# A change to a kernel

A Trainium2 kernel in raw Bass. Each change is traced through the code before it is run; then its result is given, and at the end why.

## The inputs

From the reference program:

~~~python
kernel_name = 'mk_recurrent_d2_jaxref_r8_6c4351'
~~~

The reference program's inputs, by name, type and shape:

~~~text
L0_attn_x: float32 [16, 512, 128]
L0_attn_x_proj_w: float32 [64, 128]
L0_attn_dt_proj_w: float32 [128, 32]
L0_attn_dt_proj_b: float32 [128]
L0_attn_A_log: float32 [128, 16]
L0_attn_D: float32 [128]
L0_attn_x_proj_b_w: float32 [64, 128]
L0_attn_dt_proj_b_w: float32 [128, 32]
L0_attn_dt_proj_b_b: float32 [128]
L0_attn_A_b_log: float32 [128, 16]
L0_attn_D_b: float32 [128]
L0_ffn_router_w: float32 [128, 8]
L0_ffn_w1: float32 [128, 512]
L0_ffn_b1: float32 [512]
L0_ffn_w2: float32 [512, 128]
L0_ffn_b2: float32 [128]
L1_attn_W_in: float32 [384, 128]
L1_attn_W_zxbcdt: float32 [772, 128]
L1_attn_conv_w: float32 [512, 4]
L1_attn_conv_b: float32 [512]
L1_attn_dt_bias: float32 [4]
L1_attn_A_log: float32 [4]
L1_attn_D_param: float32 [4]
L1_attn_norm_pre_w: float32 [128]
L1_attn_norm_gated_w: float32 [256]
L1_attn_W_out: float32 [128, 256]
L1_ffn_wqkv: float32 [2, 128, 1536]
L1_ffn_q_scale: float32 [2, 64]
L1_ffn_k_scale: float32 [2, 64]
L1_ffn_wo: float32 [2, 512, 128]
L1_ffn_ln_g: float32 [2, 128]
L1_ffn_ln_b: float32 [2, 128]
L1_ffn_w1: float32 [2, 128, 682]
L1_ffn_b1: float32 [2, 682]
L1_ffn_w2: float32 [2, 341, 128]
L1_ffn_b2: float32 [2, 128]
~~~

## The kernel

This version passes the check below. Parts that the changes do not touch are left out, as marked.

~~~python
from contextlib import ExitStack
import numpy as np
import concourse.bass as bass
from concourse import mybir
F32 = mybir.dt.float32
BF16 = mybir.dt.bfloat16
I32 = mybir.dt.int32
ALU = mybir.AluOpType
ACT = mybir.ActivationFunctionType
AX = mybir.AxisListType
NB, T, D = 16, 512, 128
P = 128
NT = T // P
NS, RK = 16, 32
FH = 512
NE = 8
HM, PM, DI = 4, 64, 256
TAPS = 4
HA, DH, INNER = 8, 64, 512
WIN = 64
HID = 341
HT = [(0, 128), (128, 128), (256, HID - 256)]
NL = 2
EPS = 1e-5
MASKED = -1e30
WIDTHS = [("wdelta", 2 * RK), ("wbc", 2 * 96), ("dtw", D), ("dtb", 2), ("Dfb", 2), ("b1", 4), ("b2", 1),
          ("alog", 2 * NS), ("router", NE), ("w1", FH), ("w2", 4 * D),
          ("mwq", D), ("mwqr", D), ("mwz", DI), ("mwc", 512), ("mwdt", HM), ("convb", 4), ("mD", 2),
          ("npre", 1), ("ngate", 2), ("wout", 2 * D)]
for _l in range(NL):
    WIDTHS += [(f"wq{_l}", INNER), (f"wqr{_l}", INNER), (f"wk{_l}", INNER), (f"wkr{_l}", INNER),
               (f"wv{_l}", INNER), (f"wo{_l}", 4 * D), (f"w1_{_l}", 2 * HID), (f"w2_{_l}", 3 * D),
               (f"fb1_{_l}", 6), (f"fb2_{_l}", 1), (f"lg{_l}", 1), (f"lb{_l}", 1), (f"qs{_l}", 4)]
CWIDTHS = [("ident", P), ("tri", P), ("lastrow", P), ("headsum", 2), ("selbase", 32),
           ("mcos", T), ("msin", T)]
TABLES = ("cosq", "sinq", "cosk", "sink")
def offsets(widths):
    at, out = 0, {}
    for name, n in widths:
        out[name] = (at, n)
        at += n
    return out, at
WOFF, WCOLS = offsets(WIDTHS)
COFF, CCOLS = offsets(CWIDTHS)
A_JOBS = ([("xT", "a_xT", 1), ("mean", "a_xc", 1), ("var", "a_ln", 1), ("dlow", "a_dlow", 1),
           ("bc0", "a_bcr", 1), ("bc1", "a_bcr", 2), ("z0", "a_zrel", 1), ("z1", "a_zrel", 2), ("router", "a_rd", 1)]
          + [(f"up{m}", "a_h1", m + 1) for m in range(4)] + [("rbc", "a_rbc", 1)]
          + [job for k in range(2 * NS) for job in ((f"B{k}", "a_bx", k + 1), (f"C{k}", "a_Cs", k + 1))])
B_JOBS = ([("mean", "m_xc", 1), ("var", "m_ln", 1), ("mq", "m_t1", 1), ("mqr", "m_t2", 1), ("mss", "m_qln", 1)]
          + [(f"cx{t}", "m_xs", t + 1) for t in range(4)] + [(f"mz{t}", "m_sz", t + 1) for t in range(2)]
          + [("mdt", "m_dtz", 1), ("acs", "m_acs", 1), ("acl", "m_dlast", 1), ("ab0", "m_ld", 1)]
          + [(f"ab{q}", "m_ea", q) for q in range(1, NT)]
          + [("G", "m_G", 1), ("bt", "m_bt", 1), ("xt0", "m_xdt", 1), ("xt1", "m_xdt", 2)]
          + [(f"st{q}", "m_st", q + 1) for q in range(NT - 1)]
          + [("y0", "m_y2", 1), ("y1", "m_y2", 2), ("yss", "m_yln", 1), ("mo", "m_sm1", 1)])
UNITS = [(q, g) for q in range(NT) for g in range(HA // 2)]
NU = len(UNITS)
LAG_T, LAG_V = 2, 3
for _l in range(NL):
    for _m in range(4):
        B_JOBS += [(f"{_k}{_l}{_m}", _s, 4 * _l + _m + 1)
                   for _k, _s in (("q", "t_qc"), ("qr", "t_qr"), ("k", "t_kc"), ("kr", "t_kr"))]
    B_JOBS += [(f"nrm{_l}", "t_nrm", _l + 1)] + [(f"v{_l}{_q}", "t_v", 4 * _l + _q + 1) for _q in range(NT)]
    B_JOBS += [(f"vh{_l}{_q}", "t_vh", 3 * _l + _q) for _q in range(1, NT)]
    B_JOBS += [(f"rk{_l}{_m}", "t_k", 4 * _l + _m + 1) for _m in range(4)]
    for _n in range(NU + LAG_V + 1):
        if _n < NU:
            B_JOBS += [(f"S{_l}_{_n}", "t_P", NU * _l + _n + 1)]
        if LAG_T <= _n < NU + LAG_T:
            B_JOBS += [(f"PT{_l}_{_n - LAG_T}", "t_PT", NU * _l + _n - LAG_T + 1)]
        if _n > LAG_V and (_n - LAG_V) % 4 == 0:
            B_JOBS += [(f"oT{_l}{(_n - LAG_V) // 4 - 1}", "t_oT", 4 * _l + (_n - LAG_V) // 4)]
    B_JOBS += [(f"wo{_l}", "f_xa", _l + 1), (f"lmean{_l}", "f_xc", _l + 1), (f"lvar{_l}", "f_ln", _l + 1)]
    for _m in range(3):
        B_JOBS += [(f"fg{_l}{_m}", "f_gl", 3 * _l + _m + 1), (f"fa{_l}{_m}", "f_ha", 3 * _l + _m + 1)]
    B_JOBS += [(f"fd{_l}", "f_y", _l + 1)]
B_JOBS += [("xo", "xo", 1)]
SCAN = 9
A_END = SCAN + 2 * NS
A_SLOTS = A_END + 1
LAYER = 16
UNIT = 8
UNITS_END = UNIT + NU + LAG_V + 1
LAYER_SLOTS = UNITS_END + 5
B_END = LAYER + NL * LAYER_SLOTS
B_SLOTS = B_END + 2
PER = dict(load=16, store=16, a_mid=2, a_bch=2, a_bcr=2, a_zabs=2, a_zrel=2, a_top=4, a_h1=4, a_down=4,
           a_dA=2 * NS, a_Cs=2 * NS, a_bx=2 * NS, a_h=2 * NS, a_hc=2 * NS, a_yacc=2 * NS,
           m_xs=4, m_sz=2, m_ea=3, m_ld=4, m_L=4, m_M=4, m_Ce=3, m_xdt=2, m_sttmp=2, m_st=3, m_y2=2, m_y3=2,
           m_ysq=2, t_xs=2 * NL, f_xs=2 * NL, t_nrm=NL, t_clip=NL, t_rqk=NL, t_rq8=NL, t_vh=3 * NL, t_vo=3 * NL, t_S0=NU * NL,
           t_max=NU * NL, t_bias=NU * NL, t_P=NU * NL, t_PT=NU * NL, t_O=NU * NL, f_gl=3 * NL, f_ha=3 * NL)
for _s in ("t_qc", "t_qr", "t_kc", "t_kr", "t_qsq", "t_ksq", "t_q", "t_ksum", "t_k", "t_v", "t_rinv", "t_on", "t_oT"):
    PER[_s] = 4 * NL
for _s in ("f_xa", "f_xc", "f_sq", "f_ln", "f_r", "f_xr", "f_hn", "f_y"):
    PER[_s] = NL
def build(nc, x, wpack, cpack, mask, tables, taps, rowpack, out):
    ctx = ExitStack()
    with ctx:
        def sb(name, shape, dt=F32):
            return ctx.enter_context(nc.sbuf_tensor(name, [P] + shape, dt))
        sems = {}
        def sem(name):
            if name not in sems:
                sems[name] = ctx.enter_context(nc.semaphore(name))
            return sems[name]
        def step(name, i, k=None):
            per = PER.get(name, 1)
            return sem(name), i * per + (per if k is None else k)
        def later(i):
            return not isinstance(i, int) or i > 0
        def before(name, i, k=None):
            per = PER.get(name, 1)
            return sem(name), i * per + ((per if k is None else k) - per)
        banks = [ctx.enter_context(nc.psum_tensor(f"bank{b}", [P, 512], F32)) for b in range(8)]
        y_acc, o_acc = banks[2], banks[7]
        rings = {"A": (banks[0:2], A_JOBS), "B": (banks[3:7], B_JOBS)}
        def place(ring, job):
            bs, jobs = rings[ring]
            n = [j[0] for j in jobs].index(job)
            b = n % len(bs)
            return bs[b], b, n // len(bs), len(range(b, len(jobs), len(bs)))
        def bank(ring, job):
            return place(ring, job)[0]
        def reader(ring, job):
            bs, jobs = rings[ring]
            n = [j[0] for j in jobs].index(job)
            if n >= len(bs):
                return jobs[n - len(bs)], False
            return jobs[n + (len(jobs) - 1 - n) // len(bs) * len(bs)], True
        def used(ring, job, i):
            return later(i) or not reader(ring, job)[1]
        def vacant(ring, job, i):
            (_, name, k), earlier = reader(ring, job)
            return before(name, i, k) if earlier else step(name, i, k)
        def full(ring, job):
            return sem(f"{ring}bank{place(ring, job)[1]}_full")
        def filled(ring, job, i):
            _, b, k, per = place(ring, job)
            return sem(f"{ring}bank{b}_full"), i * per + k + 1
        W = sb("W", [WCOLS])
        C = sb("C", [CCOLS])
        def w(name, a=0, b=None, rows=slice(0, P)):
            at, n = WOFF[name]
            return W[rows, at + a:at + (n if b is None else b)]
        def c(name, a=0, b=None, rows=slice(0, P)):
            at, n = COFF[name]
            return C[rows, at + a:at + (n if b is None else b)]
        ident = c("ident")
        rows_b = sb("rows_b", [2 * 16])
# ... lines 150 to 154 left out
        mask16 = sb("mask16", [384], BF16)
        sel16 = sb("sel16", [32], BF16)
        neg_a = sb("neg_a", [2 * NS])
        dsum = sb("dsum", [1])
        wz_f, wdt_f = w("mwz"), w("mwdt")
# ... lines 160 to 163 left out
        x_tok = sb("x_tok", [NT, D])
        xT = sb("xT", [T])
        xc = sb("xc", [T])
        xsq = sb("xsq", [T])
        xn = sb("xn", [T])
        dlow = sb("dlow", [T])
        parts = sb("parts", [2, T], BF16)
        rt = sb("rt", [4, NT, NE])
        rs = sb("rs", [6, NT])
        rw = sb("rw", [NT, 2])
        gate = sb("gate", [T])
        delta = sb("delta", [2, T])
        u = sb("u", [2, T])
        zmask = u[:, :, :].bitcast(I32)
        x1 = sb("x1", [T])
        dA, Cs, bx, hst, hc = [sb(name, [2, T]) for name in ("dA", "Cs", "bx", "hst", "hc")]
        ez, zrel, zp, h1, bcr = dA, Cs, bx, hst, hc
        rstd, fo, ys, rbc = xsq, xc, xsq, dlow
        x1b = sb("x1b", [T])
        xn2 = sb("xn2", [T])
        rsB = sb("rsB", [T])
        xs0 = sb("xs0", [T + 1])
        hpad = sb("hpad", [T + 3])
        mq = sb("mq", [T])
        dtk = sb("dtk", [10, 16])
        dtm = sb("dtm", [16], I32)
        dt = sb("dt", [16])
        dta = sb("dta", [16])
        acs = sb("acs", [16])
        dlast = sb("dlast", [16])
        decay = sb("decay", [16])
        etot = sb("etot", [16])
        sm = sb("sm", [T])
        tmp1 = sb("tmp1", [2, T])
        tmp2 = sb("tmp2", [2, T])
        nrm = sb("nrm", [3, 64])
        rq8 = sb("rq8", [32])
# ... lines 201 to 211 left out
        PT = sb("PT", [2, 384])
        on = sb("on", [2, INNER])
# ... lines 214 to 229 left out
        alog_row = rows_b[:, 16:32]
        def over(ap, n):
            return ap.unsqueeze(2).to_broadcast([ap.shape[0], ap.shape[1], n])
        def each(ap, n):
            return ap.unsqueeze(1).to_broadcast([ap.shape[0], n, ap.shape[1]])
        def wait_alone(e, name, i, k=None):
            per = PER.get(name, 1)
            value = i * per + (per if k is None else k)
            if not isinstance(i, int):
                value = e.snap(value)
            e.wait_ge(sem("setup"), SETUP)
            e.wait_ge(sem(name), value)
        x_v = x.rearrange("b (q p) d -> b p q d", p=P)
        out_v = out.rearrange("b (q p) d -> b p q d", p=P)
        def share(stage):
            at = [next(stage)]
            def upto(slot):
                while at[0] <= slot:
                    at[0] = next(stage, B_SLOTS)
            return upto
        def both(stage_a, stage_b):
            a, b = share(stage_a), share(stage_b)
            for slot in range(B_SLOTS):
                b(slot)
                a((slot + 1) * A_SLOTS // B_SLOTS - 1)
        def alone(stage):
            share(stage)(B_SLOTS - 1)
        def run(e, stage_a, stage_b):
            alone(stage_a(0))
            both(stage_a(1), stage_b(0))
            with e.Fori(2, NB) as i:
                both(stage_a(i), stage_b(e.snap(i - 1)))
            alone(stage_b(NB - 1))
        block = ctx.enter_context(nc.Block())
        @block.sync
        def _(sp):
            sp.dma_start(W[:, :], wpack).then_inc(sem("weights"), 16)
            sp.dma_start(C[:, :], cpack).then_inc(sem("consts"), 16)
            sp.dma_start(Pm[:, 0, :], mask).then_inc(sem("mask"), 16)
            for l in range(NL):
                sp.dma_start(rot[:, l], tables.rearrange("n p t -> p n t")).then_inc(sem("tables"), 16)
            sp.dma_start(wc_f[:, :, :], taps.partition_broadcast(P)).then_inc(sem("taps"), 16)
            sp.dma_start(rows_b[:, :], rowpack.partition_broadcast(P)).then_inc(sem("rows"), 16)
            def stage_a(i):
                yield 0
                if later(i):
                    sp.wait_ge(*before("a_xT", i))
                src = x_v[i] if isinstance(i, int) else x_v[bass.ds(i, 1)].rearrange("b p q d -> (b p) q d")
                sp.dma_start(x_tok[:, :, :], src).then_inc(sem("load"), 16)
            def stage_b(i):
                yield B_END + 1
                sp.wait_ge(*step("xo", i))
                dst = out_v[i] if isinstance(i, int) else out_v[bass.ds(i, 1)].rearrange("b p q d -> (b p) q d")
                sp.dma_start(dst, xo[:, :].rearrange("p (q d) -> p q d", q=NT)).then_inc(sem("store"), 16)
            run(sp, stage_a, stage_b)
            sp.wait_ge(sem("store"), NB * 16)
        @block.tensor
        def _(pe):
            mm = nc.tensor.matmul
            pe.wait_ge(sem("setup"), SETUP)
            def stage_a(i):
                pe.wait_ge(*step("load", i))
                if used("A", "xT", i):
                    pe.wait_ge(*vacant("A", "xT", i))
                b = bank("A", "xT")
                for q in range(NT):
                    last = nc.tensor.transpose(b[:, q * P:(q + 1) * P], x_tok[:, q, :], ident)
                last.then_inc(full("A", "xT"), 1)
# ... lines 298 to 307 left out
                b = bank("A", "var")
                mm(b[:, :], inv128[:, :], xsq[:, :], start=True, stop=True).then_inc(full("A", "var"), 1)
                yield 3
                pe.wait_ge(*step("a_xn", i))
                if used("A", "dlow", i):
                    pe.wait_ge(*vacant("A", "dlow", i))
# ... lines 314 to 335 left out
                def down(m):
                    pe.wait_ge(*step("a_h1", i, m + 1))
                    if m == 0:
                        if later(i):
                            pe.wait_ge(*before("a_y", i))
                    mm(y_acc[:, :], w("w2", m * D, m * D + D), h1[:, m % 2, :], start=(m == 0), stop=(m == 3))\
                        .then_inc(sem("a_down"), 1)
# ... lines 343 to 356 left out
                if used("A", "rbc", i):
                    pe.wait_ge(*vacant("A", "rbc", i))
                b = bank("A", "rbc")
                for q in range(NT):
                    last = mm(b[:, q * P:(q + 1) * P], rs[:, 5, q:q + 1].to_broadcast([P, P]), ident,
                              start=True, stop=True)
                last.then_inc(full("A", "rbc"), 1)
                def accumulate(k):
                    pe.wait_ge(*step("a_hc", i, k + 1))
                    if k == 0:
                        pe.wait_ge(*step("a_fo", i))
                    mm(y_acc[:, :], ident, hc[:, k % 2, :], start=(k == 0), stop=(k == 2 * NS - 1))\
                        .then_inc(sem("a_yacc"), 1)
                yield SCAN
                pe.wait_ge(*step("a_parts", i))
                for k in range(2 * NS):
                    yield SCAN + k
                    d, s = k // NS, k % NS
                    for name, o in (("B", 0), ("C", NS)):
                        if used("A", f"{name}{k}", i):
                            pe.wait_ge(*vacant("A", f"{name}{k}", i))
                        b = bank("A", f"{name}{k}")
                        mm(b[:, :], sel16[0:96, o + s:o + s + 1].to_broadcast([96, P]), parts[0:96, d, :], start=True, stop=True)\
                            .then_inc(full("A", f"{name}{k}"), 1)
                    if k >= 2:
                        accumulate(k - 2)
                yield A_END
                accumulate(2 * NS - 2)
                accumulate(2 * NS - 1)
            def norm_sum(ring, job, i, weights, rhs):
                if used(ring, job, i):
                    pe.wait_ge(*vacant(ring, job, i))
                b = bank(ring, job)
                mm(b[:, :], weights, rhs, start=True, stop=True).then_inc(full(ring, job), 1)
            def stage_b(i):
                pe.wait_ge(*step("m_x1b", i))
                norm_sum("B", "mean", i, inv128[:, :], x1b[:, :])
                yield 1
                pe.wait_ge(*step("m_xsq", i))
                norm_sum("B", "var", i, inv128[:, :], tmp2[:, 0, :])
                yield 2
                pe.wait_ge(*step("m_xn", i))
# ... lines 399 to 435 left out
                for q in range(NT):
# ... lines 437 to 440 left out
                    for h in range(HM):
                        n = q * HM + h
                        last = mm(b[:, h * P:(h + 1) * P], acs[:, n:n + 1].to_broadcast([P, P]), ident,
                                  start=True, stop=True)
                    last.then_inc(full("B", f"ab{q}"), 1)
# ... lines 446 to 502 left out
                for l in range(NL):
# ... lines 504 to 554 left out
                    def scores(n, hh):
# ... lines 556 to 575 left out
                        if q > 0:
                            last = mm(b[:, prev:prev + WIN], qk[r, 0, g, qs], qk[r, 1, g, q * P - WIN:q * P],
                                      start=False, stop=True, skip_group_check=True)
                        last.then_inc(full("B", f"S{l}_{n}") if hh else sem("t_S0"), 1)
                    def turn(n):
                        q, g = UNITS[n]
                        pe.wait_ge(*step("t_P", i, NU * l + n + 1))
                        if used("B", f"PT{l}_{n}", i):
                            pe.wait_ge(*vacant("B", f"PT{l}_{n}", i))
                        b = bank("B", f"PT{l}_{n}")
                        for m in range(2 if q == 0 else 3):
                            last = nc.tensor.transpose(b[:, m * P:(m + 1) * P], Pm[:, n % 3, m * P:(m + 1) * P], ident)
                        last.then_inc(full("B", f"PT{l}_{n}"), 1)
# ... lines 589 to 649 left out
                    for m, (at, n) in enumerate(HT):
                        for kind, o in (("fg", HID), ("fa", 0)):
                            if used("B", f"{kind}{l}{m}", i):
                                pe.wait_ge(*vacant("B", f"{kind}{l}{m}", i))
                            b = bank("B", f"{kind}{l}{m}")
                            mm(b[0:n, :], w(f"w1_{l}", o + at, o + at + n), tmp1[:, 1, :], start=True, stop=True)\
                                .then_inc(full("B", f"{kind}{l}{m}"), 1)
                    yield at_l + UNITS_END + 4
                    if used("B", f"fd{l}", i):
# ... lines 659 to 675 left out
        def _(act):
# ... lines 677 to 679 left out
            def shifted(dst, src, name, after, i, k):
                act.wait_ge(*step(after, i, k))
                nc.scalar.copy(dst[0:64, 0:T], src[0:64, :]).then_inc(sem(name), 1)
                nc.scalar.copy(dst[64:P, 1:T + 1], src[64:P, :]).then_inc(sem(name), 1)
            f(neg_a[:, :], w("alog"), ACT.Exp).then_inc(sem("expA"), 1)
            f(neg_am[:, :], alog_row, ACT.Exp).then_inc(sem("expA"), 1)
            act.wait_ge(sem("setup"), SETUP)
            def stage_a(i):
                act.wait_ge(*filled("A", "xT", i))
                b = bank("A", "xT")
                if later(i):
                    act.wait_ge(*before("a_x1", i))
                nc.scalar.copy(xT[:, :], b[:, :]).then_inc(sem("a_xT"), 1)
                yield 1
                act.wait_ge(*step("a_xc", i))
                f(xsq[:, :], xc[:, :], ACT.Square).then_inc(sem("a_xsq"), 1)
                yield 2
                act.wait_ge(*filled("A", "var", i))
                b = bank("A", "var")
                f(xsq[:, :], b[:, :], ACT.Ln, bias=col_eps[:, 0:1]).then_inc(sem("a_ln"), 1)
                act.wait_ge(*step("a_ln", i))
                f(rstd[:, :], xsq[:, :], ACT.Exp, scale=-0.5).then_inc(sem("a_rstd"), 1)
                yield 3
                act.wait_ge(*filled("A", "dlow", i))
                b = bank("A", "dlow")
                nc.scalar.copy(dlow[0:64, :], b[0:64, :]).then_inc(sem("a_dlow"), 1)
                for d in range(2):
                    act.wait_ge(*filled("A", f"bc{d}", i))
                    b = bank("A", f"bc{d}")
                    nc.scalar.copy(parts[0:96, d, :], b[0:96, :]).then_inc(sem("a_bch"), 1)
                yield 4
                for d in range(2):
                    act.wait_ge(*filled("A", f"z{d}", i))
                    b = bank("A", f"z{d}")
                    f(ez[:, d, :], b[:, :], ACT.Abs, bias=w("dtb", d, d + 1)).then_inc(sem("a_zabs"), 1)
                    f(zrel[:, d, :], b[:, :], ACT.Relu, bias=w("dtb", d, d + 1)).then_inc(sem("a_zrel"), 1)
                yield 5
                act.wait_ge(*step("a_zabs", i))
                f(ez[:, :, :], ez[:, :, :], ACT.Exp, scale=-1.0).then_inc(sem("a_ez"), 1)
                act.wait_ge(*step("a_ez", i))
                f(delta[:, :, :], ez[:, :, :], ACT.Ln, bias=col_one[:, 0:1]).then_inc(sem("a_lz"), 1)
                act.wait_ge(*step("a_rd", i))
                f(rt[:, 1], rt[:, 0], ACT.Exp).then_inc(sem("a_re"), 1)
                for m in range(4):
                    yield 5 + m // 2
                    act.wait_ge(*filled("A", f"up{m}", i))
                    b = bank("A", f"up{m}")
                    if m >= 2:
                        act.wait_ge(*step("a_down", i, m - 1))
                    f(h1[:, m % 2, :], b[:, :], ACT.Gelu_apprx_tanh, bias=w("b1", m, m + 1)).then_inc(sem("a_h1"), 1)
                yield 7
                act.wait_ge(*filled("A", "rbc", i))
                b = bank("A", "rbc")
                nc.scalar.copy(rbc[:, :], b[:, :]).then_inc(sem("a_rbc"), 1)
                yield 8
                act.wait_ge(*step("a_fo", i))
                f(gate[:, :], fo[:, :], ACT.Silu).then_inc(sem("a_gate"), 1)
                yield SCAN
                act.wait_ge(*step("a_delta", i))
                for k in range(2 * NS):
                    yield SCAN + k
                    if k >= 2:
                        act.wait_ge(*step("a_h", i, k - 1))
                    f(dA[:, k % 2, :], delta[:, k // NS, :], ACT.Exp, scale=neg_a[:, k:k + 1])\
                        .then_inc(sem("a_dA"), 1)
                    act.wait_ge(*filled("A", f"C{k}", i))
                    b = bank("A", f"C{k}")
                    if k >= 2:
                        act.wait_ge(*step("a_hc", i, k - 1))
                    nc.scalar.copy(Cs[:, k % 2, :], b[:, :]).then_inc(sem("a_Cs"), 1)
            def stage_b(i):
                act.wait_ge(*step("a_x1", i))
                if later(i):
                    act.wait_ge(*before("x2", i))
                nc.scalar.copy(x1b[:, :], x1[:, :]).then_inc(sem("m_x1b"), 1)
                act.wait_ge(*step("m_xc", i))
                f(tmp2[:, 0, :], tmp1[:, 0, :], ACT.Square).then_inc(sem("m_xsq"), 1)
                yield 1
                act.wait_ge(*filled("B", "var", i))
                b = bank("B", "var")
                f(rsB[:, :], b[:, :], ACT.Ln, bias=col_eps[:, 0:1]).then_inc(sem("m_ln"), 1)
                act.wait_ge(*step("m_ln", i))
                f(rsB[:, :], rsB[:, :], ACT.Exp, scale=-0.5).then_inc(sem("m_r"), 1)
                yield 2
                shifted(xs0, xn2, "t_xs", "m_xn", i, 1)
                act.wait_ge(*step("m_q", i))
                f(tmp2[:, 0, :], mq[:, :], ACT.Square).then_inc(sem("m_qsq"), 1)
                yield 3
# ... lines 768 to 804 left out
                b = bank("B", "bt")
                nc.scalar.copy(btok[:, :, :], b[:, :].rearrange("p (q n) -> p q n", q=NT)).then_inc(sem("m_bt"), 1)
                yield 14
                for g in range(2):
# ... lines 809 to 816 left out
                for l in range(NL):
                    at_l = LAYER + l * LAYER_SLOTS
                    for m in range(4):
                        yield at_l + m
                        for kind, (job, done) in enumerate((("q", "t_qsq"), ("k", "t_ksq"))):
                            act.wait_ge(*filled("B", f"{job}{l}{m}", i))
                            b = bank("B", f"{job}{l}{m}")
                            f(sqk[:, kind, m, :], b[:, :], ACT.Square).then_inc(sem(done), 1)
                    yield at_l + 4
                    act.wait_ge(*filled("B", f"nrm{l}", i))
                    b = bank("B", f"nrm{l}")
                    f(nrm[:, 0, :], b[:, 0:64], ACT.Sqrt).then_inc(sem("t_nrm"), 1)
                    for q in range(NT):
                        yield at_l + 4 + q // 2
                        act.wait_ge(*filled("B", f"v{l}{q}", i))
                        b = bank("B", f"v{l}{q}")
                        nc.scalar.copy(vt[:, q, :], b[:, :]).then_inc(sem("t_v"), 1)
                    for q in range(1, NT):
                        yield at_l + 5 + q // 2
# ... lines 836 to 840 left out
                        act.wait_ge(*step("t_v", i, 4 * l + q))
                        nc.scalar.copy(vbd[WIN:P, q - 1, :, DH:P], odd).then_inc(sem("t_vo"), 1)
                    for n in range(NU + LAG_V + 1):
                        yield at_l + UNIT + n
# ... lines 845 to 857 left out
                        if LAG_T <= n < NU + LAG_T:
# ... lines 859 to 862 left out
                            if k >= 2:
                                act.wait_ge(*step("t_O", i, NU * l + k - 1))
                            nc.scalar.copy(PT[:, k % 2, 0:wd], b[:, 0:wd]).then_inc(sem("t_PT"), 1)
                        if n > LAG_V and (n - LAG_V) % 4 == 0:
                            q = (n - LAG_V) // 4 - 1
# ... lines 868 to 898 left out
                b = bank("B", "xo")
                if later(i):
                    act.wait_ge(*before("store", i))
                nc.scalar.copy(xo[:, :], b[:, :]).then_inc(sem("xo"), 1)
            run(act, stage_a, stage_b)
        @block.vector
        def _(dve):
            v = nc.vector
            steps = [0]
            def done(ins):
                steps[0] += 1
                ins.then_inc(sem("setup"), 1)
                dve.wait_ge(sem("setup"), steps[0])
# ... lines 912 to 919 left out
            dve.wait_ge(sem("weights"), 16)
            dve.wait_ge(sem("taps"), 16)
            dve.wait_ge(sem("tables"), 16 * NL)
            dve.wait_ge(sem("expA"), 2)
            done(v.tensor_copy(ident16[:, :], ident))
            dve.wait_ge(sem("mask"), 16)
            done(v.tensor_copy(mask16[:, :], Pm[:, 0, :]))
            done(v.tensor_copy(sel16[0:96, :], c("selbase", rows=slice(0, 96))))
            done(v.tensor_scalar(neg_a[:, :], neg_a[:, :], -1.0, None, ALU.mult))
            done(v.tensor_scalar(neg_am[:, :], neg_am[:, :], -1.0, None, ALU.mult))
# ... lines 930 to 935 left out
            for g in range(2):
                done(v.tensor_scalar(wout_f[:, g, :], wout_f[:, g, :], w("ngate", g, g + 1), None, ALU.mult))
            for l in range(NL):
                for n in range(len(TABLES)):
                    done(v.tensor_scalar(rot[:, l, n, :], rot[:, l, n, :], w(f"qs{l}", n, n + 1), None, ALU.mult))
            assert steps[0] == SETUP
            def stage_a(i):
                yield 1
                dve.wait_ge(*filled("A", "mean", i))
                b = bank("A", "mean")
                v.tensor_tensor(xc[:, :], xT[:, :], b[:, :], ALU.subtract).then_inc(sem("a_xc"), 1)
                yield 2
                dve.wait_ge(*step("a_rstd", i))
                v.tensor_tensor(xn[:, :], xc[:, :], rstd[:, :], ALU.mult).then_inc(sem("a_xn"), 1)
                yield 3
                for d in range(2):
                    dve.wait_ge(*filled("A", f"bc{d}", i))
                    b = bank("A", f"bc{d}")
                    dve.wait_ge(*step("a_bch", i, d + 1))
                    v.tensor_tensor(bcr[0:96, d, :], b[0:96, :], parts[0:96, d, :], ALU.subtract)\
                        .then_inc(sem("a_bcr"), 1)
                dve.wait_ge(*step("a_bcr", i))
                for r in (slice(32, 64), slice(64, 96)):
                    v.tensor_copy(parts[r, :, :], bcr[r, :, :]).then_inc(sem("a_mid"), 1)
                yield 4
                dve.wait_ge(*filled("A", "router", i))
                b = bank("A", "router")
                lg = b[:, 0:NT * NE].rearrange("p (q e) -> p q e", q=NT)
                v.tensor_reduce(rs[:, 0, :], lg, AX.X, ALU.max).then_inc(sem("a_rmax"), 1)
                dve.wait_ge(*step("a_rmax", i))
                v.tensor_tensor(rt[:, 0], lg, over(rs[:, 0, :], NE), ALU.subtract).then_inc(sem("a_rd"), 1)
                yield 5
                dve.wait_ge(*step("a_re", i))
                v.tensor_reduce(rs[:, 1, :], rt[:, 1], AX.X, ALU.add).then_inc(sem("a_rsum"), 1)
                dve.wait_ge(*step("a_rsum", i))
                v.reciprocal(rs[:, 2, :], rs[:, 1, :]).then_inc(sem("a_rrec"), 1)
                dve.wait_ge(*step("a_rrec", i))
# ... lines 973 to 998 left out
                dve.wait_ge(*step("a_zrel", i))
                v.tensor_tensor(delta[:, :, :], delta[:, :, :], zrel[:, :, :], ALU.add).then_inc(sem("a_delta"), 1)
                dve.wait_ge(*step("a_delta", i))
                v.tensor_tensor(u[:, :, :], delta[:, :, :], each(xn[:, :], 2), ALU.mult).then_inc(sem("a_u"), 1)
                yield 7
                dve.wait_ge(*step("a_down", i))
                dve.wait_ge(*step("a_rbc", i))
                v.scalar_tensor_tensor(out=fo[:, :], in0=y_acc[:, :], scalar=w("b2"), in1=rbc[:, :],
                                       op0=ALU.add, op1=ALU.mult).then_inc(sem("a_fo"), 1)
                yield SCAN
                dve.wait_ge(*step("a_u", i))
                for k in range(2 * NS):
                    yield SCAN + k
                    d = k // NS
                    dve.wait_ge(*filled("A", f"B{k}", i))
                    b = bank("A", f"B{k}")
                    v.tensor_tensor(bx[:, k % 2, :], u[:, d, :], b[:, :], ALU.mult).then_inc(sem("a_bx"), 1)
                    dve.wait_ge(*step("a_bx", i, k + 1))
                    dve.wait_ge(*step("a_dA", i, k + 1))
                    if k >= 2:
                        dve.wait_ge(*step("a_hc", i, k - 1))
                    o, a, b = hst[:, k % 2, :], dA[:, k % 2, :], bx[:, k % 2, :]
                    if d:
                        o, a, b = o[:, ::-1], a[:, ::-1], b[:, ::-1]
                    v.tensor_tensor_scan(o, a, b, 0.0, ALU.mult, ALU.add).then_inc(sem("a_h"), 1)
                yield A_END
                dve.wait_ge(*step("a_yacc", i))
                v.scalar_tensor_tensor(out=ys[:, :], in0=xn[:, :], scalar=dsum[:, 0:1], in1=y_acc[:, :],
                                       op0=ALU.mult, op1=ALU.add).then_inc(sem("a_y"), 1)
# ... lines 1028 to 1034 left out
            def stage_b(i):
# ... lines 1036 to 1136 left out
                for l in range(NL):
# ... lines 1138 to 1172 left out
                    for n in range(NU + LAG_V + 1):
                        yield at_l + UNIT + n
                        if n < NU:
                            q, g = UNITS[n]
                            dve.wait_ge(*filled("B", f"S{l}_{n}", i))
                            b = bank("B", f"S{l}_{n}")
                            wd = P if q == 0 else P + WIN
                            v.tensor_reduce(mx[:, n % 4, :], b[:, 0:2 * wd].rearrange("p (h j) -> p h j", h=2),
                                            AX.X, ALU.max).then_inc(sem("t_max"), 1)
                            dve.wait_ge(*step("t_max", i, NU * l + n + 1))
                            at = 8 * q + 2 * g
                            v.scalar_tensor_tensor(out=bias[:, n % 4, :], in0=mx[:, n % 4, :], scalar=-1.0,
                                                   in1=rq8[:, at:at + 2], op0=ALU.mult, op1=ALU.mult)\
                                .then_inc(sem("t_bias"), 1)
                        if n >= LAG_V and (n - LAG_V) % 4 == 3 and n < NU + LAG_V:
                            q = (n - LAG_V) // 4
                            dve.wait_ge(*step("t_P", i, NU * l + 4 * q + 4))
# ... lines 1190 to 1201 left out
                    if l == 0:
                        if later(i):
                            dve.wait_ge(*before("store", i))
                    v.tensor_tensor(xa[:, :], xin[:, :], b[:, :], ALU.add).then_inc(sem("f_xa"), 1)
# ... lines 1206 to 1232 left out
                v.tensor_tensor(x2[:, :], x1b[:, :], tmp1[:, 0, :], ALU.add).then_inc(sem("x2"), 1)
            run(dve, stage_a, stage_b)
        @block.gpsimd
        def _(pool):
            g_ = nc.gpsimd
            pool.wait_ge(sem("setup"), SETUP)
            prior = []
            def stage_a(i):
                yield 4
                pool.wait_ge(*step("a_mid", i))
                if prior:
                    pool.wait_ge(*prior[-1])
                g_.tensor_tensor(parts[64:96, :, :], bcr[64:96, :, :], parts[64:96, :, :], ALU.subtract)\
                    .then_inc(sem("a_parts"), 1)
                prior.append(step("a_parts", i))
                for k in range(2 * NS):
                    yield SCAN + k
                    pool.wait_ge(*step("a_h", i, k + 1))
                    pool.wait_ge(*step("a_Cs", i, k + 1))
                    if k >= 2:
                        pool.wait_ge(*step("a_yacc", i, k - 1))
                    if prior:
                        pool.wait_ge(*prior[-1])
                    g_.tensor_tensor(hc[:, k % 2, :], hst[:, k % 2, :], Cs[:, k % 2, :], ALU.mult)\
                        .then_inc(sem("a_hc"), 1)
                    prior.append(step("a_hc", i, k + 1))
            def stage_b(i):
                prior.clear()
                yield 2
                pool.wait_ge(*step("m_t1", i))
                pool.wait_ge(*step("m_t2", i))
                if prior:
                    pool.wait_ge(*prior[-1])
                g_.tensor_tensor(mq[:, :], tmp1[:, 1, :], tmp2[:, 1, :], ALU.add).then_inc(sem("m_q"), 1)
                prior.append(step("m_q", i))
                yield 11
                for q in range(1, NT):
                    pool.wait_ge(*step("m_ea", i, q))
                    if prior:
                        pool.wait_ge(*prior[-1])
                    g_.tensor_tensor(big1[:, q], big1[:, q], each(xbc[:, 3, q * P:(q + 1) * P], HM), ALU.mult)\
                        .then_inc(sem("m_Ce"), 1)
                    prior.append(step("m_Ce", i, q))
                yield 12
                pool.wait_ge(*step("m_xdt", i))
                pool.wait_ge(*step("m_decay", i))
                if prior:
                    pool.wait_ge(*prior[-1])
                g_.tensor_tensor(xdd[:, :, :, :].rearrange("p q h d -> p (q h) d"),
                                 xdt[:, :, :, :].rearrange("p q h d -> p (q h) d"), over(decay[:, :], PM), ALU.mult)\
                    .then_inc(sem("m_xdd"), 1)
                prior.append(step("m_xdd", i))
                yield 14
                for g in range(2):
                    pool.wait_ge(*step("m_y2", i, g + 1))
                    pool.wait_ge(*step("m_sz", i, g + 1))
                    if prior:
                        pool.wait_ge(*prior[-1])
                    g_.tensor_tensor(y3[:, g, :], tmp1[:, g, :], sz[:, g, :], ALU.mult).then_inc(sem("m_y3"), 1)
                    prior.append(step("m_y3", i, g + 1))
                yield 15
                pool.wait_ge(*step("m_sm1", i))
                if prior:
                    pool.wait_ge(*prior[-1])
                g_.tensor_tensor(sm[:, :], tmp1[:, 0, :], mq[:, :], ALU.add).then_inc(sem("m_sm"), 1)
                prior.append(step("m_sm", i))
                for l in range(NL):
                    for m in range(4):
                        yield LAYER + l * LAYER_SLOTS + m
                        for kind, (dr, summed) in enumerate((("t_qr", "t_q"), ("t_kr", "t_ksum"))):
                            s = kind
                            pool.wait_ge(*step(dr, i, 4 * l + m + 1))
                            if prior:
                                pool.wait_ge(*prior[-1])
                            g_.tensor_tensor(qk[:, kind, m, :], tmp1[:, s, :], tmp2[:, s, :], ALU.add)\
                                .then_inc(sem(summed), 1)
                            prior.append(step(summed, i, 4 * l + m + 1))
            run(pool, stage_a, stage_b)
SETUP = 7 + 3 + 3 + 2 + TAPS + 1 + 2 + len(TABLES) * NL
def shape_constants():
    cp = np.zeros((P, CCOLS), np.float32)
    def put(name, a):
        at, n = COFF[name]
        cp[:a.shape[0], at:at + n] = a
# ... lines 1317 to 1326 left out
    mask = np.concatenate([m[:, WIN:], m[:, :WIN], m[:, :WIN], m[:, WIN:]], 1)
# ... lines 1328 to 1330 left out
    put("mcos", np.tile(np.concatenate([np.cos(fr), np.cos(fr)], 0), (16, 1)))
    put("msin", np.tile(np.concatenate([-np.sin(fr), np.sin(fr)], 0), (16, 1)))
# ... lines 1333 to 1338 left out
    tables = np.zeros((len(TABLES), P, T), np.float32)
    for name, a in (("cosq", np.concatenate([cos * sc, cos * sc], 0)),
# ... lines 1341 to 1343 left out
        tables[TABLES.index(name)] = np.tile(a.astype(np.float32), (2, 1))
    return cp, mask, tables
def lay_out(g):
    wp = np.zeros((P, WCOLS), np.float32)
    def put(name, a):
        at, n = WOFF[name]
        wp[:a.shape[0], at:at + n] = a.reshape(a.shape[0], -1)
# ... lines 1351 to 1376 left out
    for l in range(NL):
# ... lines 1378 to 1394 left out
        put(f"lg{l}", g["L1_ffn_ln_g"][l].reshape(D, 1))
        put(f"lb{l}", g["L1_ffn_ln_b"][l].reshape(D, 1))
        qs, ks = np.tile(g["L1_ffn_q_scale"][l], 2), np.tile(g["L1_ffn_k_scale"][l], 2)
        sw = swap64[:P]
        put(f"qs{l}", np.stack([qs, qs[sw], ks, ks[sw]], 1))
    rows = np.concatenate([np.tile(g["L1_attn_dt_bias"], NT), np.tile(g["L1_attn_A_log"], NT)])
    return wp, np.ascontiguousarray(g["L1_attn_conv_w"].T), rows
def kernel(**inputs):
    import concourse.bacc as bacc
    from concourse.bass_utils import run_bass_kernel_spmd
    g = {k: np.asarray(v) for k, v in inputs.items()}
    wp, taps, rows = lay_out(g)
    cp, mask, tables = shape_constants()
    arrays = {"x": np.ascontiguousarray(g["L0_attn_x"]), "wpack": wp, "cpack": cp, "mask": mask,
              "tables": tables, "taps": taps, "rowpack": rows}
    nc = bacc.Bacc("TRN2", target_bir_lowering=False, num_devices=1)
    args = [nc.dram_tensor(k, a.shape, F32, kind="ExternalInput").ap() for k, a in arrays.items()]
    out = nc.dram_tensor("out", (NB, T, D), F32, kind="ExternalOutput").ap()
    build(nc, *args, out)
    return run_bass_kernel_spmd(nc, [arrays], core_ids=[0]).results[0]["out"]
~~~

## The check

Each version is built for the chip and then run in the instruction-level simulator with its race detector on. The run must end, and the outputs must be finite and agree with the reference within bounds. A version can fail by a data race, a semaphore race, a deadlock, NaN or inf, wrong values, a read of memory that it has not written, or a refusal by the build. The simulator fills memory that was never written with NaN and refuses most reads of bytes that still belong to an earlier tile.

## Change 1, to the kernel above

~~~diff
--- before.py
+++ after.py
@@ -45,7 +45,7 @@
 A_JOBS = ([("xT", "a_xT", 1), ("mean", "a_xc", 1), ("var", "a_ln", 1), ("dlow", "a_dlow", 1),
            ("bc0", "a_bcr", 1), ("bc1", "a_bcr", 2), ("z0", "a_zrel", 1), ("z1", "a_zrel", 2), ("router", "a_rd", 1)]
           + [(f"up{m}", "a_h1", m + 1) for m in range(4)] + [("rbc", "a_rbc", 1)]
-          + [job for k in range(2 * NS) for job in ((f"B{k}", "a_bx", k + 1), (f"C{k}", "a_Cs", k + 1))])
+          + [job for k in range(2 * NS) for job in ((f"B{k}", "a_bx", k + 1),)])
 B_JOBS = ([("mean", "m_xc", 1), ("var", "m_ln", 1), ("mq", "m_t1", 1), ("mqr", "m_t2", 1), ("mss", "m_qln", 1)]
           + [(f"cx{t}", "m_xs", t + 1) for t in range(4)] + [(f"mz{t}", "m_sz", t + 1) for t in range(2)]
           + [("mdt", "m_dtz", 1), ("acs", "m_acs", 1), ("acl", "m_dlast", 1), ("ab0", "m_ld", 1)]
@@ -85,7 +85,7 @@
 B_END = LAYER + NL * LAYER_SLOTS
 B_SLOTS = B_END + 2
 PER = dict(load=16, store=16, a_mid=2, a_bch=2, a_bcr=2, a_zabs=2, a_zrel=2, a_top=4, a_h1=4, a_down=4,
-           a_dA=2 * NS, a_Cs=2 * NS, a_bx=2 * NS, a_h=2 * NS, a_hc=2 * NS, a_yacc=2 * NS,
+           a_dA=2 * NS, a_Cs=16 * 2 * NS, a_crow=2, a_cout=32, a_bx=2 * NS, a_h=2 * NS, a_hc=2 * NS, a_yacc=2 * NS,
            m_xs=4, m_sz=2, m_ea=3, m_ld=4, m_L=4, m_M=4, m_Ce=3, m_xdt=2, m_sttmp=2, m_st=3, m_y2=2, m_y3=2,
            m_ysq=2, t_xs=2 * NL, f_xs=2 * NL, t_nrm=NL, t_clip=NL, t_rqk=NL, t_rq8=NL, t_vh=3 * NL, t_vo=3 * NL, t_S0=NU * NL,
            t_max=NU * NL, t_bias=NU * NL, t_P=NU * NL, t_PT=NU * NL, t_O=NU * NL, f_gl=3 * NL, f_ha=3 * NL)
@@ -93,7 +93,7 @@
     PER[_s] = 4 * NL
 for _s in ("f_xa", "f_xc", "f_sq", "f_ln", "f_r", "f_xr", "f_hn", "f_y"):
     PER[_s] = NL
-def build(nc, x, wpack, cpack, mask, tables, taps, rowpack, out):
+def build(nc, x, wpack, cpack, mask, tables, taps, rowpack, crows, out):
     ctx = ExitStack()
     with ctx:
         def sb(name, shape, dt=F32):
@@ -179,6 +179,7 @@
         dA, Cs, bx, hst, hc = [sb(name, [2, T]) for name in ("dA", "Cs", "bx", "hst", "hc")]
         ez, zrel, zp, h1, bcr = dA, Cs, bx, hst, hc
         rstd, fo, ys, rbc = xsq, xc, xsq, dlow
+        crow = xsq
         x1b = sb("x1b", [T])
         xn2 = sb("xn2", [T])
         rsB = sb("rsB", [T])
@@ -276,6 +277,21 @@
                     sp.wait_ge(*before("a_xT", i))
                 src = x_v[i] if isinstance(i, int) else x_v[bass.ds(i, 1)].rearrange("b p q d -> (b p) q d")
                 sp.dma_start(x_tok[:, :, :], src).then_inc(sem("load"), 16)
+                yield 4
+                sp.wait_ge(*step("a_crow", i))
+                for d in range(2):
+                    sp.dma_start(crows[d], crow[32 * d + NS:32 * d + 2 * NS, :]).then_inc(sem("a_cout"), 16)
+                yield SCAN - 1
+                rows_out = step("a_cout", i)
+                value = sp.snap(rows_out[1]) if later(i) and not isinstance(i, int) else rows_out[1]
+                sp.wait_ge(*step("a_delta", i))
+                sp.wait_ge(rows_out[0], value)
+                for k in range(2 * NS):
+                    yield SCAN + k
+                    if k >= 2:
+                        sp.wait_ge(*step("a_hc", i, k - 1))
+                    row = crows[k // NS, k % NS:k % NS + 1, :]
+                    sp.dma_start(Cs[:, k % 2, :], row.to_broadcast([P, T])).then_inc(sem("a_Cs"), 16)
             def stage_b(i):
                 yield B_END + 1
                 sp.wait_ge(*step("xo", i))
@@ -372,12 +388,11 @@
                 for k in range(2 * NS):
                     yield SCAN + k
                     d, s = k // NS, k % NS
-                    for name, o in (("B", 0), ("C", NS)):
-                        if used("A", f"{name}{k}", i):
-                            pe.wait_ge(*vacant("A", f"{name}{k}", i))
-                        b = bank("A", f"{name}{k}")
-                        mm(b[:, :], sel16[0:96, o + s:o + s + 1].to_broadcast([96, P]), parts[0:96, d, :], start=True, stop=True)\
-                            .then_inc(full("A", f"{name}{k}"), 1)
+                    if used("A", f"B{k}", i):
+                        pe.wait_ge(*vacant("A", f"B{k}", i))
+                    b = bank("A", f"B{k}")
+                    mm(b[:, :], sel16[0:96, s:s + 1].to_broadcast([96, P]), parts[0:96, d, :], start=True, stop=True)\
+                        .then_inc(full("A", f"B{k}"), 1)
                     if k >= 2:
                         accumulate(k - 2)
                 yield A_END
@@ -707,6 +722,9 @@
                     act.wait_ge(*filled("A", f"bc{d}", i))
                     b = bank("A", f"bc{d}")
                     nc.scalar.copy(parts[0:96, d, :], b[0:96, :]).then_inc(sem("a_bch"), 1)
+                    if d == 0:
+                        act.wait_ge(*step("a_xn", i))
+                    nc.scalar.copy(crow[32 * d:32 * d + 32, :], b[32 * d:32 * d + 32, :]).then_inc(sem("a_crow"), 1)
                 yield 4
                 for d in range(2):
                     act.wait_ge(*filled("A", f"z{d}", i))
@@ -742,11 +760,6 @@
                         act.wait_ge(*step("a_h", i, k - 1))
                     f(dA[:, k % 2, :], delta[:, k // NS, :], ACT.Exp, scale=neg_a[:, k:k + 1])\
                         .then_inc(sem("a_dA"), 1)
-                    act.wait_ge(*filled("A", f"C{k}", i))
-                    b = bank("A", f"C{k}")
-                    if k >= 2:
-                        act.wait_ge(*step("a_hc", i, k - 1))
-                    nc.scalar.copy(Cs[:, k % 2, :], b[:, :]).then_inc(sem("a_Cs"), 1)
             def stage_b(i):
                 act.wait_ge(*step("a_x1", i))
                 if later(i):
@@ -951,7 +964,7 @@
                 for d in range(2):
                     dve.wait_ge(*filled("A", f"bc{d}", i))
                     b = bank("A", f"bc{d}")
-                    dve.wait_ge(*step("a_bch", i, d + 1))
+                    dve.wait_ge(*step("a_crow", i, d + 1))
                     v.tensor_tensor(bcr[0:96, d, :], b[0:96, :], parts[0:96, d, :], ALU.subtract)\
                         .then_inc(sem("a_bcr"), 1)
                 dve.wait_ge(*step("a_bcr", i))
@@ -1248,7 +1261,7 @@
                 for k in range(2 * NS):
                     yield SCAN + k
                     pool.wait_ge(*step("a_h", i, k + 1))
-                    pool.wait_ge(*step("a_Cs", i, k + 1))
+                    pool.wait_ge(*step("a_Cs", i, 16 * (k + 1)))
                     if k >= 2:
                         pool.wait_ge(*step("a_yacc", i, k - 1))
                     if prior:
@@ -1410,5 +1423,6 @@
     nc = bacc.Bacc("TRN2", target_bir_lowering=False, num_devices=1)
     args = [nc.dram_tensor(k, a.shape, F32, kind="ExternalInput").ap() for k, a in arrays.items()]
     out = nc.dram_tensor("out", (NB, T, D), F32, kind="ExternalOutput").ap()
-    build(nc, *args, out)
+    crows = nc.dram_tensor("crows", (2, NS, T), F32, kind="Internal").ap()
+    build(nc, *args, crows, out)
     return run_bass_kernel_spmd(nc, [arrays], core_ids=[0]).results[0]["out"]
~~~

### Trace

1. Diff, hunk by hunk.
 - `A_JOBS`: the `C{k}` jobs go; ring A (banks 0 and 1) has 14 + 32 = 46 jobs.
 - `PER`: `a_Cs` becomes 512 per batch; new `a_crow=2`, `a_cout=32`.
 - `build` takes `crows`, an Internal DRAM tensor (2, 16, 512).
 - `crow = xsq`, a new alias.
 - sync: two stores of `crow` rows to `crows`, then 32 broadcast loads into `Cs`.
 - tensor: only the `B{k}` matmul remains.
 - scalar: two `crow` copies added at slot 3; the `Cs` copy and its two waits removed.
 - vector: `a_bch` wait becomes `a_crow`.
 - gpsimd: the `a_Cs` wait becomes `16 * (k + 1)`.
 - `kernel`: passes `crows`.

2. Ring A. Indices: xT 0, mean 1, var 2, dlow 3, bc0 4, bc1 5, z0 6, z1 7, router 8, up0..up3 9..12, rbc 13, B0 14, B31 45. B0 is on bank 0 and waits on job 12, `a_h1` count 4. B1 waits on rbc. B2 waits on B0, `a_bx` 1. B31 waits on B29. In the next batch xT waits on job 44 (B30) and mean on job 45 (B31). Each bank has 23 jobs, and `place` derives the count from the list, so `filled` follows. Closed.

3. Does the new ScalarE read of the bc banks have protection? The copy reads `b[32 * d:32 * d + 32, :]` and increments `a_crow`. VectorE waits `a_crow` at d+1 before reading the same bank, so the two engines do not meet there. z0 takes the bank after `a_bcr` 1, which follows that. The `a_bch` wait is gone, yet the `parts` copy precedes the `crow` copy on ScalarE, whose queue is strict FIFO, and `a_crow` fires at the later one's completion. Closed by queue order plus that count.

4. Is `xsq` free when `crow` is written? It holds `rstd`, read by VectorE for `xn`. At d = 0 there is `act.wait_ge(*step("a_xn", i))`. VectorE makes `xn` at slot 2, ScalarE waits at slot 3, so no cycle. The matmul `var` read xsq before `a_ln`. Next writer is `ys` at A_END, behind `a_yacc`, which needs `hc`, `a_Cs`, and the sync engine's `a_cout` wait. The store's reads are finished by then. Closed on the printed lines; lines 973 to 998 are left out.

5. Rows and values. sel16 columns 0..15 pick B and 16..31 pick C. `parts` rows 32:64 take the residue of rows 32:64, and rows 64:96 the next, so the bank must carry 32 values three times. For d = 0 the copy fills partitions 0..31 and the store takes 16..31. For d = 1 it fills 32..63 from replica rows 32..63 and the store takes 48..63. `crows[d, s]` is C of state s. For k = 17 the load takes `crows[1, 1:2, :]`, matching d = 1, s = 1. All fp32, so no cast on the sync queue. The ScalarE operands start at partitions 0 and 32. Closed; lay_out is partly left out.

6. DRAM write then read. Two stores increment `a_cout` by 32 in all; the wait is 32(i+1), the total, so no partial mix can meet it. The loads start after it. In batch i+1, `crows` is rewritten after `a_crow`, which depends on xT, on `a_x1` of batch i, and through `a_yacc` on all 32 loads' consumers. Closed.

7. `Cs` buffer. It aliases `zrel`; its reader is the `delta` add, and sync waits `a_delta` before k = 0. Slot k % 2 is rewritten at k after `a_hc` k-1, meaning product k-2 is done: k = 2 waits for count 1, k = 31 for count 30. The next batch's `zrel` write lies behind `a_x1`. The buffer reuse holds.

8. Deadlock by slots. A_SLOTS = 42. NU = 16, UNITS_END = 28, LAYER_SLOTS = 33, B_END = 82, B_SLOTS = 84, so stage A advances one slot per two B slots. Stage A slot 40 is issued at B slot 81, before the sync store at 83. Sync waits `a_crow` at 4 (made at 3), `a_delta` at 8 (made by slot 6), and `a_hc` of two trips earlier. No wait looks forward, so no cycle shows.

9. Waits removed with the ScalarE block: filled C{k} and `a_hc` k-1. They guarded the bank and `Cs`, both no longer touched there. `dA` keeps its `a_h` wait.

10. Which increments can meet the `a_Cs` waits? Each load is `.then_inc(sem("a_Cs"), 16)` on one semaphore. Trips 0 and 1 have no wait between them (`if k >= 2`), so loads 0 and 1 are both in flight. Pool's first wait is value 16. Is load 0 complete when it passes? The Trainium skill on DMA says the engines each post +1 independently, completion is not FIFO per issuing engine, and two DMAs in flight sharing one semaphore can let such a wait pass early. Here 12 from load 0 and 4 from load 1 make 16.

11. Later trips. Load 2 waits `a_hc` 1, which proves only load 0. Load 1 can still be in flight, while Pool's wait for product 1 is value 32; 16 + 13 + 3 also meets it. At k = 16, load 16 goes out after `a_hc` 15 (product 14), with load 15 possibly open, and value 256 is ambiguous. At k = 31, load 30 may be open and value 496 is ambiguous. Only value 512 is a full total. Could a single-queue order close this? All loads are 128 partitions from the sync queue, so each SDMA engine processes them in turn, but nothing orders one engine's load 0 against another's load 1. The code has no intermediate wait. The suspicion stands.

12. Other shared DMA semaphores: `tables` is awaited only at its total of 32, and `load` and `store` have one in flight behind `a_xT` and `store` waits. So `a_Cs` is the first semaphore awaited midway through overlapping DMAs.

13. Weighing. Banks, aliases, DRAM order and slots close. The open fault is the `a_Cs` count, present on the first two trips of batch 0 on every schedule where the second load is issued before the first finishes. The forecast is a semaphore race; an early read of `Cs` would be its companion data race. The remaining doubt is whether the detector takes same-queue DMAs as ordered.

Verdict before the run: it fails with a semaphore race (chance of passing: 20 in 100).

### Result

The version failed with a semaphore race.

~~~text
SemaphoreRace: Pool (I-8510) waits for semaphore $110 a_Cs >= 16, which can be met by SP (I-65) (incremented it to 16) and also by SP (I-66) (incremented it to 32): on hardware the wait may pass after either.
~~~

## Why change 1 failed

Another version passed the same check. Against the failing version:

~~~diff
--- before.py
+++ after.py
@@ -85,7 +85,7 @@
 B_END = LAYER + NL * LAYER_SLOTS
 B_SLOTS = B_END + 2
 PER = dict(load=16, store=16, a_mid=2, a_bch=2, a_bcr=2, a_zabs=2, a_zrel=2, a_top=4, a_h1=4, a_down=4,
-           a_dA=2 * NS, a_Cs=16 * 2 * NS, a_crow=2, a_cout=32, a_bx=2 * NS, a_h=2 * NS, a_hc=2 * NS, a_yacc=2 * NS,
+           a_dA=2 * NS, a_C0=16 * NS, a_C1=16 * NS, a_crow=2, a_cout=32, a_bx=2 * NS, a_h=2 * NS, a_hc=2 * NS, a_yacc=2 * NS,
            m_xs=4, m_sz=2, m_ea=3, m_ld=4, m_L=4, m_M=4, m_Ce=3, m_xdt=2, m_sttmp=2, m_st=3, m_y2=2, m_y3=2,
            m_ysq=2, t_xs=2 * NL, f_xs=2 * NL, t_nrm=NL, t_clip=NL, t_rqk=NL, t_rq8=NL, t_vh=3 * NL, t_vo=3 * NL, t_S0=NU * NL,
            t_max=NU * NL, t_bias=NU * NL, t_P=NU * NL, t_PT=NU * NL, t_O=NU * NL, f_gl=3 * NL, f_ha=3 * NL)
@@ -291,7 +291,7 @@
                     if k >= 2:
                         sp.wait_ge(*step("a_hc", i, k - 1))
                     row = crows[k // NS, k % NS:k % NS + 1, :]
-                    sp.dma_start(Cs[:, k % 2, :], row.to_broadcast([P, T])).then_inc(sem("a_Cs"), 16)
+                    sp.dma_start(Cs[:, k % 2, :], row.to_broadcast([P, T])).then_inc(sem(f"a_C{k % 2}"), 16)
             def stage_b(i):
                 yield B_END + 1
                 sp.wait_ge(*step("xo", i))
@@ -1261,7 +1261,7 @@
                 for k in range(2 * NS):
                     yield SCAN + k
                     pool.wait_ge(*step("a_h", i, k + 1))
-                    pool.wait_ge(*step("a_Cs", i, 16 * (k + 1)))
+                    pool.wait_ge(*step(f"a_C{k % 2}", i, 16 * (k // 2 + 1)))
                     if k >= 2:
                         pool.wait_ge(*step("a_yacc", i, k - 1))
                     if prior:
~~~

The sync loop issues all 32 broadcast loads with `.then_inc(sem("a_Cs"), 16)` on one semaphore. Its only wait inside the loop, `if k >= 2: sp.wait_ge(*step("a_hc", i, k - 1))`, does not stand between loads 0 and 1. Both can therefore be in flight when Pool waits for `16 * (k + 1)` = 16 at k = 0. The message names this wait and two SP increments, I-65 to 16 and I-66 to 32. They are likely loads 0 and 1 of the first batch.

The deciding rule comes from the Trainium skill on DMA. The engines finish independently, the semaphore counts their +1s, and two DMAs in flight on one semaphore can fill each other's count. Twelve from load 0 and four from load 1 already make 16.

The repair uses `a_C{k % 2}` in both the load and the wait, with `a_C0=16 * NS, a_C1=16 * NS`. Load k goes out after `a_hc` k-1, that is after product k-2. That product had waited for `16 * ((k - 2) // 2 + 1)` on the same semaphore, so load k-2 had fully landed. Each semaphore then has one load in flight, which is a cure and not a silencing.

A chip would be harmed: Pool could multiply by stale bytes in `Cs`. The skill page reports stale partitions measured on trn2 in this pattern. This kernel on a chip: not run.

The trace in hindsight. Step 10 decided it: two loads without a wait between them, and a first wait at 16. Its 12 + 4 recounts, as do step 11's values 32, 256, 496 and 512 and step 8's 42, 28, 33, 82 and 84.

Step 11 overstates with "The code has no intermediate wait". From k = 2 each load has `sp.wait_ge(*step("a_hc", i, k - 1))` before it, which leaves only load k-1 possibly open, as the same step says earlier.

The result settles step 13's doubt: the increments of these same-queue DMAs were not taken as ordered. Step 5's replica rows rest on `lay_out`, and step 6's `a_x1` chain and step 8's `a_delta` slot on left-out lines. The early read of `Cs` named in step 13 follows from the same count, and the passing version does not have it.

To carry over. When a compute copy is replaced by double-buffered DMA loads, check for every wait below the semaphore's final total whether another load on that semaphore can be in flight, ordered neither after the wait nor after the loads that the wait counts. Two buffers filled at once and awaited one at a time need one semaphore each.
